# Attention phase: start offsets for the eviction and score-tile semaphores, and the waits that count them

A Trainium2 kernel in raw Bass, reviewed for correctness before it was run.

## The reference

~~~python
import numpy as np
import jax
import jax.numpy as jnp
def _softmax(x, axis=-1):
    return jax.nn.softmax(x, axis=axis)
def _gelu(x):
    return jax.nn.gelu(x, approximate=True)
def _silu(x):
    return jax.nn.silu(x)
def _sigmoid(x):
    return jax.nn.sigmoid(x)
def _layernorm(x, axis=-1, eps=1e-05):
    m = jnp.mean(x, axis=axis, keepdims=True)
    v = jnp.var(x, axis=axis, keepdims=True)
    return (x - m) / jnp.sqrt(v + eps)
def _scatter_add(tgt, idx, src, axis=0):
    return tgt.at[idx].add(src)
def _segment_sum(src, seg, n):
    return jax.ops.segment_sum(src, seg, n)
kernel_name = 'mk_macaron_d1_jaxref_r8_70c780'
def setup_inputs(seed: int=0):
    np.random.seed(seed)
    _w = jnp.asarray
    def _L0_attn_setup():
        import jax, jax.numpy as jnp
        import numpy as np
        HEADS = 16
        def _binarize(W):
            alpha = jnp.mean(jnp.abs(W), axis=tuple(range(1, W.ndim)), keepdims=True)
            B = W + jax.lax.stop_gradient(jnp.sign(W) - W)
            return alpha * B
        def _binlinear(x, W, b):
            Wb = _binarize(W)
            return jnp.einsum('btc,oc->bto', x, Wb) + b
        key = jax.random.key(seed)
        ks = jax.random.split(key, 9)
        dim = 128
        B, T = (4, 256)
        inp = {'x': jax.random.normal(ks[0], (B, T, dim), jnp.float32), 'Wq': jax.random.normal(ks[1], (dim, dim), jnp.float32) * 0.02, 'bq': jax.random.normal(ks[2], (dim,), jnp.float32) * 0.02, 'Wk': jax.random.normal(ks[3], (dim, dim), jnp.float32) * 0.02, 'bk': jax.random.normal(ks[4], (dim,), jnp.float32) * 0.02, 'Wv': jax.random.normal(ks[5], (dim, dim), jnp.float32) * 0.02, 'bv': jax.random.normal(ks[6], (dim,), jnp.float32) * 0.02, 'Wp': jax.random.normal(ks[7], (dim, dim), jnp.float32) * 0.02, 'bp': jax.random.normal(ks[8], (dim,), jnp.float32) * 0.02}
        return inp
    _L0_attn_in = _L0_attn_setup()
    def _L0_ffn_setup():
        import jax, jax.numpy as jnp
        import numpy as np
        DIM = 128
        DEPTH = 2
        HEADS = 8
        DIM_HEAD = 64
        WINDOW = 64
        INNER = HEADS * DIM_HEAD
        HID = int(DIM * 4 * 2 / 3)
        B, N = (2, 1024)
        QK_SCALE = 8.0
        def shift_token(t):
            t1, t2 = jnp.split(t, 2, axis=-1)
            t2 = jnp.pad(t2, ((0, 0), (1, 0), (0, 0)))[:, :-1]
            return jnp.concatenate([t1, t2], axis=-1)
        def l2norm(t):
            return t / jnp.clip(jnp.linalg.norm(t, axis=-1, keepdims=True), 1e-12)
        def rotate_half(x):
            x1, x2 = jnp.split(x, 2, axis=-1)
            return jnp.concatenate([-x2, x1], axis=-1)
        def rotary_xpos(q, k):
            n = q.shape[-2]
            half_idx = jnp.arange(0, DIM_HEAD, 2, dtype=jnp.float32)
            inv_freq = 1.0 / 10000.0 ** (half_idx / DIM_HEAD)
            t = jnp.arange(n, dtype=jnp.float32)
            freqs = t[:, None] * inv_freq[None, :]
            freqs = jnp.concatenate([freqs, freqs], axis=-1)
            base = (half_idx + 0.4 * DIM_HEAD) / (1.4 * DIM_HEAD)
            power = (t - n // 2) / float(WINDOW // 2)
            scale = base[None, :] ** power[:, None]
            scale = jnp.concatenate([scale, scale], axis=-1)
            cos, sin = (jnp.cos(freqs), jnp.sin(freqs))
            q = q * cos * scale + rotate_half(q) * sin * scale
            k = k * cos / scale + rotate_half(k) * sin / scale
            return (q, k)
        def local_attention(q, k, v):
            b, h, n, d = q.shape
            w = n // WINDOW
            bq = q.reshape(b, h, w, WINDOW, d) * QK_SCALE
            bk = k.reshape(b, h, w, WINDOW, d)
            bv = v.reshape(b, h, w, WINDOW, d)
            def look_around(t):
                p = jnp.pad(t, ((0, 0), (0, 0), (1, 0), (0, 0), (0, 0)))
                return jnp.concatenate([p[:, :, :w], p[:, :, 1:]], axis=3)
            bk, bv = (look_around(bk), look_around(bv))
            bt = jnp.arange(n).reshape(w, WINDOW)
            btp = jnp.pad(bt, ((1, 0), (0, 0)), constant_values=-1)
            btk = jnp.concatenate([btp[:w], btp[1:]], axis=1)
            sim = jnp.einsum('bhwid,bhwjd->bhwij', bq, bk)
            i = bt[:, :, None]
            j = btk[:, None, :]
            mask = (i < j) | (i > j + WINDOW) | (j == -1)
            sim = jnp.where(mask, -jnp.finfo(sim.dtype).max, sim)
            attn = jax.nn.softmax(sim, axis=-1)
            out = jnp.einsum('bhwij,bhwjd->bhwid', attn, bv)
            return out.reshape(b, h, n, d)
        def _layer(x, wqkv, qs, ksc, wo, lg, lb, w1, b1, w2, b2):
            b, n, _ = x.shape
            h = shift_token(x)
            qkv = h @ wqkv
            q, k, v = jnp.split(qkv, 3, axis=-1)
            to_heads = lambda t: t.reshape(b, n, HEADS, DIM_HEAD).transpose(0, 2, 1, 3)
            q, k, v = (to_heads(q), to_heads(k), to_heads(v))
            q = l2norm(q) * qs
            k = l2norm(k) * ksc
            q, k = rotary_xpos(q, k)
            o = local_attention(q, k, v)
            o = o.transpose(0, 2, 1, 3).reshape(b, n, INNER)
            x = x + o @ wo
            h = shift_token(x)
            mu = h.mean(-1, keepdims=True)
            var = h.var(-1, keepdims=True)
            h = (h - mu) / jnp.sqrt(var + 1e-05) * lg + lb
            h = h @ w1 + b1
            a, g = jnp.split(h, 2, axis=-1)
            h = a * jax.nn.gelu(g, approximate=False)
            x = x + h @ w2 + b2
            return x
        key = jax.random.key(seed)
        ks = jax.random.split(key, 6)
        return {'x': jax.random.normal(ks[0], (B, N, DIM), jnp.float32), 'wqkv': jax.random.normal(ks[1], (DEPTH, DIM, 3 * INNER), jnp.float32) * 0.02, 'q_scale': jnp.ones((DEPTH, DIM_HEAD), jnp.float32), 'k_scale': jnp.ones((DEPTH, DIM_HEAD), jnp.float32), 'wo': jax.random.normal(ks[2], (DEPTH, INNER, DIM), jnp.float32) * 0.02, 'ln_g': jnp.ones((DEPTH, DIM), jnp.float32), 'ln_b': jnp.zeros((DEPTH, DIM), jnp.float32), 'w1': jax.random.normal(ks[3], (DEPTH, DIM, 2 * HID), jnp.float32) * 0.02, 'b1': jnp.zeros((DEPTH, 2 * HID), jnp.float32), 'w2': jax.random.normal(ks[4], (DEPTH, HID, DIM), jnp.float32) * 0.02, 'b2': jnp.zeros((DEPTH, DIM), jnp.float32)}
    _L0_ffn_in = _L0_ffn_setup()
    _d = {'L0_attn_x': _L0_attn_in['x'], 'L0_attn_Wq': _L0_attn_in['Wq'], 'L0_attn_bq': _L0_attn_in['bq'], 'L0_attn_Wk': _L0_attn_in['Wk'], 'L0_attn_bk': _L0_attn_in['bk'], 'L0_attn_Wv': _L0_attn_in['Wv'], 'L0_attn_bv': _L0_attn_in['bv'], 'L0_attn_Wp': _L0_attn_in['Wp'], 'L0_attn_bp': _L0_attn_in['bp'], 'L0_ffn_wqkv': _L0_ffn_in['wqkv'], 'L0_ffn_q_scale': _L0_ffn_in['q_scale'], 'L0_ffn_k_scale': _L0_ffn_in['k_scale'], 'L0_ffn_wo': _L0_ffn_in['wo'], 'L0_ffn_ln_g': _L0_ffn_in['ln_g'], 'L0_ffn_ln_b': _L0_ffn_in['ln_b'], 'L0_ffn_w1': _L0_ffn_in['w1'], 'L0_ffn_b1': _L0_ffn_in['b1'], 'L0_ffn_w2': _L0_ffn_in['w2'], 'L0_ffn_b2': _L0_ffn_in['b2']}
    _x0 = _d['L0_attn_x']
    _d['L0_attn_x'] = jax.random.normal(jax.random.fold_in(jax.random.key(seed), 1), (4, 1024, 128), dtype=_x0.dtype)
    del _x0
    return _d
def reference(L0_attn_x, L0_attn_Wq, L0_attn_bq, L0_attn_Wk, L0_attn_bk, L0_attn_Wv, L0_attn_bv, L0_attn_Wp, L0_attn_bp, L0_ffn_wqkv, L0_ffn_q_scale, L0_ffn_k_scale, L0_ffn_wo, L0_ffn_ln_g, L0_ffn_ln_b, L0_ffn_w1, L0_ffn_b1, L0_ffn_w2, L0_ffn_b2):
    def _L0_attn_ref(x, Wq, bq, Wk, bk, Wv, bv, Wp, bp):
        import jax, jax.numpy as jnp
        import numpy as np
        HEADS = 16
        def _binarize(W):
            alpha = jnp.mean(jnp.abs(W), axis=tuple(range(1, W.ndim)), keepdims=True)
            B = W + jax.lax.stop_gradient(jnp.sign(W) - W)
            return alpha * B
        def _binlinear(x, W, b):
            Wb = _binarize(W)
            return jnp.einsum('btc,oc->bto', x, Wb) + b
        B, T, C = x.shape
        H = HEADS
        Dh = C // H
        scale = Dh ** (-0.5)
        def split_heads(t):
            return t.reshape(B, T, H, Dh).transpose(0, 2, 1, 3)
        q = split_heads(_binlinear(x, Wq, bq))
        k = split_heads(_binlinear(x, Wk, bk))
        v = split_heads(_binlinear(x, Wv, bv))
        att = jnp.einsum('bhtd,bhsd->bhts', q, k) * scale
        att = jax.nn.softmax(att, axis=-1)
        y = jnp.einsum('bhts,bhsd->bhtd', att, v)
        y = y.transpose(0, 2, 1, 3).reshape(B, T, C)
        return _binlinear(y, Wp, bp)
    def _L0_ffn_ref(x, wqkv, q_scale, k_scale, wo, ln_g, ln_b, w1, b1, w2, b2):
        import jax, jax.numpy as jnp
        import numpy as np
        DIM = 128
        DEPTH = 2
        HEADS = 8
        DIM_HEAD = 64
        WINDOW = 64
        INNER = HEADS * DIM_HEAD
        HID = int(DIM * 4 * 2 / 3)
        B, N = (2, 1024)
        QK_SCALE = 8.0
        def shift_token(t):
            t1, t2 = jnp.split(t, 2, axis=-1)
            t2 = jnp.pad(t2, ((0, 0), (1, 0), (0, 0)))[:, :-1]
            return jnp.concatenate([t1, t2], axis=-1)
        def l2norm(t):
            return t / jnp.clip(jnp.linalg.norm(t, axis=-1, keepdims=True), 1e-12)
        def rotate_half(x):
            x1, x2 = jnp.split(x, 2, axis=-1)
            return jnp.concatenate([-x2, x1], axis=-1)
        def rotary_xpos(q, k):
            n = q.shape[-2]
            half_idx = jnp.arange(0, DIM_HEAD, 2, dtype=jnp.float32)
            inv_freq = 1.0 / 10000.0 ** (half_idx / DIM_HEAD)
            t = jnp.arange(n, dtype=jnp.float32)
            freqs = t[:, None] * inv_freq[None, :]
            freqs = jnp.concatenate([freqs, freqs], axis=-1)
            base = (half_idx + 0.4 * DIM_HEAD) / (1.4 * DIM_HEAD)
            power = (t - n // 2) / float(WINDOW // 2)
            scale = base[None, :] ** power[:, None]
            scale = jnp.concatenate([scale, scale], axis=-1)
            cos, sin = (jnp.cos(freqs), jnp.sin(freqs))
            q = q * cos * scale + rotate_half(q) * sin * scale
            k = k * cos / scale + rotate_half(k) * sin / scale
            return (q, k)
        def local_attention(q, k, v):
            b, h, n, d = q.shape
            w = n // WINDOW
            bq = q.reshape(b, h, w, WINDOW, d) * QK_SCALE
            bk = k.reshape(b, h, w, WINDOW, d)
            bv = v.reshape(b, h, w, WINDOW, d)
            def look_around(t):
                p = jnp.pad(t, ((0, 0), (0, 0), (1, 0), (0, 0), (0, 0)))
                return jnp.concatenate([p[:, :, :w], p[:, :, 1:]], axis=3)
            bk, bv = (look_around(bk), look_around(bv))
            bt = jnp.arange(n).reshape(w, WINDOW)
            btp = jnp.pad(bt, ((1, 0), (0, 0)), constant_values=-1)
            btk = jnp.concatenate([btp[:w], btp[1:]], axis=1)
            sim = jnp.einsum('bhwid,bhwjd->bhwij', bq, bk)
            i = bt[:, :, None]
            j = btk[:, None, :]
            mask = (i < j) | (i > j + WINDOW) | (j == -1)
            sim = jnp.where(mask, -jnp.finfo(sim.dtype).max, sim)
            attn = jax.nn.softmax(sim, axis=-1)
            out = jnp.einsum('bhwij,bhwjd->bhwid', attn, bv)
            return out.reshape(b, h, n, d)
        def _layer(x, wqkv, qs, ksc, wo, lg, lb, w1, b1, w2, b2):
            b, n, _ = x.shape
            h = shift_token(x)
            qkv = h @ wqkv
            q, k, v = jnp.split(qkv, 3, axis=-1)
            to_heads = lambda t: t.reshape(b, n, HEADS, DIM_HEAD).transpose(0, 2, 1, 3)
            q, k, v = (to_heads(q), to_heads(k), to_heads(v))
            q = l2norm(q) * qs
            k = l2norm(k) * ksc
            q, k = rotary_xpos(q, k)
            o = local_attention(q, k, v)
            o = o.transpose(0, 2, 1, 3).reshape(b, n, INNER)
            x = x + o @ wo
            h = shift_token(x)
            mu = h.mean(-1, keepdims=True)
            var = h.var(-1, keepdims=True)
            h = (h - mu) / jnp.sqrt(var + 1e-05) * lg + lb
            h = h @ w1 + b1
            a, g = jnp.split(h, 2, axis=-1)
            h = a * jax.nn.gelu(g, approximate=False)
            x = x + h @ w2 + b2
            return x
        for l in range(DEPTH):
            x = _layer(x, wqkv[l], q_scale[l], k_scale[l], wo[l], ln_g[l], ln_b[l], w1[l], b1[l], w2[l], b2[l])
        return x
    x = L0_attn_x
    x = x + 0.5 * _L0_ffn_ref(_layernorm(x, axis=-1), L0_ffn_wqkv, L0_ffn_q_scale, L0_ffn_k_scale, L0_ffn_wo, L0_ffn_ln_g, L0_ffn_ln_b, L0_ffn_w1, L0_ffn_b1, L0_ffn_w2, L0_ffn_b2)
    x = x + _L0_attn_ref(_layernorm(x, axis=-1), L0_attn_Wq, L0_attn_bq, L0_attn_Wk, L0_attn_bk, L0_attn_Wv, L0_attn_bv, L0_attn_Wp, L0_attn_bp)
    x = x + 0.5 * _L0_ffn_ref(_layernorm(x, axis=-1), L0_ffn_wqkv, L0_ffn_q_scale, L0_ffn_k_scale, L0_ffn_wo, L0_ffn_ln_g, L0_ffn_ln_b, L0_ffn_w1, L0_ffn_b1, L0_ffn_w2, L0_ffn_b2)
    return x
_drawn_inputs = setup_inputs
def setup_inputs(seed=0):
    import zlib
    import numpy as np
    out = dict(_drawn_inputs(seed))
    spreads = {'L0_ffn_q_scale': (1.0, 0.6),
     'L0_ffn_k_scale': (1.0, 0.6),
     'L0_ffn_ln_g': (1.0, 0.6),
     'L0_ffn_ln_b': (0.0, 0.8),
     'L0_ffn_b1': (0.0, 0.8),
     'L0_ffn_b2': (0.0, 0.1)}
    factors = {'L0_attn_Wq': 8.0,
     'L0_attn_bq': 28.756,
     'L0_attn_Wk': 8.0,
     'L0_attn_bk': 64.0,
     'L0_attn_Wv': 8.0,
     'L0_attn_bv': 8.0,
     'L0_attn_Wp': 8.0,
     'L0_attn_bp': 4.052,
     'L0_ffn_wqkv': 3.361,
     'L0_ffn_wo': 3.327,
     'L0_ffn_w1': 5.291,
     'L0_ffn_w2': 5.212}
    for name, (base, spread) in spreads.items():
        noise = np.random.default_rng([zlib.crc32(name.encode()), seed]).standard_normal(out[name].shape)
        drawn = base * np.exp(spread * noise) if base else spread * noise
        out[name] = jnp.asarray(drawn.astype(out[name].dtype))
    for name, factor in factors.items():
        out[name] = (out[name] * factor).astype(out[name].dtype)
    return out
~~~

## The kernel before

This version passed the check below.

Parts that the change does not touch are left out, as marked.

~~~python
from contextlib import ExitStack
import numpy as np
import concourse.bass as bass
from concourse import mybir
FP32 = mybir.dt.float32
BF16 = mybir.dt.bfloat16
ALU = mybir.AluOpType
ACT = mybir.ActivationFunctionType
AX = mybir.AxisListType
P = 128
B, T, C = 4, 1024, 128
NT = T // P
LAYERS = 2
FH, FD, WIN = 8, 64, 64
PAIRS = FH // 2
INNER = FH * FD
HID = int(C * 4 * 2 / 3)
CH = 3
HC = -(-HID // CH)
QK_SCALE = 8.0
H, DH = 16, 8
QUADS = H // 4
PARTS = 3
KROWS = PARTS * PARTS * DH
MASKED = -1e30
def rotary_tables():
    half = np.arange(0, FD, 2, dtype=np.float32)
    inv = (np.float32(1.0) / np.float32(10000.0) ** (half / np.float32(FD))).astype(np.float32)
    t = np.arange(T, dtype=np.float32)
    freqs = (t[:, None] * inv[None, :]).astype(np.float32)
    freqs = np.concatenate([freqs, freqs], axis=-1)
    base = ((half + np.float32(0.4 * FD)) / np.float32(1.4 * FD)).astype(np.float32)
    power = ((t - T // 2) / np.float32(WIN // 2)).astype(np.float32)
    scale = (base[None, :].astype(np.float64) ** power[:, None]).astype(np.float32)
# ... lines 35 to 44 left out
C_END = C_MASK_K + 3 * 64
# ... lines 46 to 69 left out
def semaphore(nc, m, ctx, name):
    handle = ctx.enter_context(nc.semaphore(name))
# ... lines 72 to 78 left out
def setup_phase(nc, m, a):
    ctx = ExitStack()
    with ctx:
        def sb(name, shape, dt=FP32):
            return ctx.enter_context(nc.sbuf_tensor(name, shape, dt))
        def sem(name):
            return semaphore(nc, m, ctx, name)
# ... lines 86 to 201 left out
def layernorm_phase(nc, m, name, dst):
    N = B * T // 512
    ctx = ExitStack()
    with ctx:
        def sb(n, shape, dt=FP32):
            return ctx.enter_context(nc.sbuf_tensor(f"{name}_{n}", shape, dt))
        def sem(n):
            return semaphore(nc, m, ctx, f"{name}_{n}")
# ... lines 210 to 254 left out
def ffn_phase(nc, m, name):
    ctx = ExitStack()
    with ctx:
        def sb(n, shape, dt=FP32):
            return ctx.enter_context(nc.sbuf_tensor(f"{name}_{n}", shape, dt))
        def sem(n):
            return semaphore(nc, m, ctx, f"{name}_{n}")
# ... lines 262 to 323 left out
        def _(pe):
            for s in (qk_ready, v_ready, tr_ready, s_ready, st_ready, pv_ready, ot_ready):
                pe.sem_inc(s, B)
            for s in (wo_ready, cen_ready, var_ready, w2_ready):
                pe.sem_inc(s, 1)
            with pe.Fori(0, LAYERS) as l:
                with pe.Fori(0, NT) as t:
# ... lines 331 to 451 left out
        def _(act):
            for s in (sq_ready, v_evicted, rn_log, rn_ready, qk_evicted, p_ready, ot_evicted):
                act.sem_inc(s, B)
            for s in (csq_ready, lv_ready, rstd_ready):
                act.sem_inc(s, 1)
            act.wait_ge(zeroed, 1)
            with act.Fori(0, LAYERS) as l:
# ... lines 459 to 516 left out
        def _(dve):
            for s in (ss_ready, ssc_ready, rot_done, qkn_ready, max_ready, rd_ready, o_ready):
                dve.sem_inc(s, B)
            for s in (x1_done, h2_staged, hn_ready):
                dve.sem_inc(s, 1)
            dve.sem_inc(out_done, NT)
            with dve.Fori(0, LAYERS) as l:
                dve.wait_ge(w2_ready, l * NT + 1)
# ... lines 525 to 602 left out
        def _(pool):
            for s in (add_done, d_ready):
                pool.sem_inc(s, B)
            for b in range(B):
                nc.gpsimd.memset(q_pad[b][:, :, :, :], 0.0)
# ... lines 608 to 622 left out
        def _(sp):
            with sp.Fori(0, LAYERS) as l:
                with sp.Fori(0, NT) as t:
# ... lines 626 to 629 left out
                    sp.wait_ge(out_done, n.it + 1)
                    for half in range(2):
                        rows = slice(64 * half, 64 * half + 64)
                        sp.dma_start(hT[rows, :, :], m.xs[rows, bass.ds(l, 1), :, bass.ds(t * P + (1 - half), P)]
                                     .rearrange("p a b t -> p (a b) t")).then_inc(ht_staged, 16)
                    for b in range(B):
# ... lines 636 to 639 left out
                    for b in range(B):
                        sp.wait_ge(v_evicted, n.cur(b))
                        sp.dma_start(v_mix[b][0:64, :, :], v_cur[b][0:64, :, :]).then_inc(vmix_done[b], 16)
def binarise_phase(nc, m, a):
    ctx = ExitStack()
    with ctx:
        def sb(n, shape, dt=FP32):
            return ctx.enter_context(nc.sbuf_tensor(f"bin_{n}", shape, dt))
        def sem(n):
            return semaphore(nc, m, ctx, f"bin_{n}")
        w = sb("w", [P, 4, C])
        positive = sb("positive", [P, 4, C])
        neg_sign = sb("neg_sign", [P, 4, C])
        total = sb("total", [P, 4])
        loaded, summed, signs, scaled, turned = (sem(s) for s in ("loaded", "summed", "signs", "scaled", "turned"))
        ctx.enter_context(nc.allow_non_contiguous_dma(reason="a few columns of parameters"))
        block = ctx.enter_context(nc.Block())
        @block.sync
        def _(sp):
            for i, name in enumerate(("Wq", "Wk", "Wv", "Wp")):
                sp.dma_start(w[:, i, :], a["L0_attn_" + name]).then_inc(loaded, 16)
            for i, name in enumerate(("bq", "bk", "bp")):
                sp.dma_start(m.att_bias[:, i:i + 1], a["L0_attn_" + name].rearrange("(p a) -> p a", a=1)).then_inc(loaded, 16)
            sp.dma_start(m.bv_row[:, :], a["L0_attn_bv"].rearrange("(a n) -> a n", a=1).broadcast_to([P, C])).then_inc(loaded, 16)
            sp.wait_ge(loaded, 16 * 8)
        @block.vector
        def _(dve):
            dve.wait_ge(loaded, 16 * 8)
            nc.vector.tensor_reduce(total[:, :], w[:, :, :], AX.X, ALU.add, apply_absolute_value=True)
            nc.vector.tensor_scalar(positive[:, :, :], w[:, :, :], 0.0, None, ALU.is_gt).then_inc(summed, 1)
            dve.wait_ge(summed, 1)
            nc.vector.scalar_tensor_tensor(neg_sign[:, :, :], w[:, :, :], 0.0, positive[:, :, :],
                                           ALU.is_lt, ALU.subtract).then_inc(signs, 1)
            dve.wait_ge(signs, 1)
            for i in range(4):
                last = nc.vector.tensor_scalar(w[:, i, :], neg_sign[:, i, :], total[:, i:i + 1], -1.0 / C, ALU.mult, ALU.mult)
            last.then_inc(scaled, 1)
            dve.wait_ge(turned, 1)
            nc.vector.tensor_copy(m.att_w[:, :, :], m.bank[0][:, :].rearrange("p (i o) -> p i o", i=4))
        @block.tensor
        def _(pe):
            pe.wait_ge(scaled, 1)
            for i in range(4):
                last = nc.tensor.transpose(m.bank[0][:, i * P:(i + 1) * P], w[:, i, :], m.ident[:, :])
            last.then_inc(turned, 1)
def project_phase(nc, m, V, scratch):
    N = B * T // 512
    ctx = ExitStack()
    with ctx:
        def sb(n, shape, dt=FP32):
            return ctx.enter_context(nc.sbuf_tensor(f"prj_{n}", shape, dt))
        def sem(n):
            return semaphore(nc, m, ctx, f"prj_{n}")
        parts = sb("parts", [P, 2, PARTS, 512], BF16)
        rest = sb("rest", [P, 2, 512])
        qk_ready, part1, rest_ready, part2, part3, v_ready, v_done = (
            sem(s) for s in ("qk_ready", "part1", "rest_ready", "part2", "part3", "v_ready", "v_done"))
        stored = [sem(f"stored{i}") for i in range(2)]
        block = ctx.enter_context(nc.Block())
        def stream(n):
            return m.xs[:, 0, n // 2, 1 + (n % 2) * 512:1 + (n % 2 + 1) * 512]
        @block.tensor
        def _(pe):
            for u in range(2 * N):
                if u >= 4:
                    pe.wait_ge(rest_ready, u - 3)
                nc.tensor.matmul(m.bank[u % 4][:, :], m.att_w[:, u % 2, :], stream(u // 2),
                                 start=True, stop=True).then_inc(qk_ready, 1)
                if u % 2:
                    n = u // 2
                    if n >= 4:
                        pe.wait_ge(v_done, n - 3)
                    for i in range(4):
                        last = nc.tensor.matmul(m.bank[4 + n % 4][:, i * P:(i + 1) * P], stream(n)[:, i * P:(i + 1) * P],
                                                m.att_w[:, 2, :], start=True, stop=True)
                    last.then_inc(v_ready, 1)
        @block.scalar
        def _(act):
            for u in range(2 * N):
                act.wait_ge(qk_ready, u + 1)
                if u >= 2:
                    act.wait_ge(stored[u % 2], 16 * PARTS * (u // 2))
                nc.scalar.activation(parts[:, u % 2, 0, :], m.bank[u % 4][:, :], ACT.Identity,
                                     bias=m.att_bias[:, u % 2:u % 2 + 1]).then_inc(part1, 1)
        @block.vector
        def _(dve):
            for u in range(2 * N):
                dve.wait_ge(part1, u + 1)
                if u >= 2:
                    dve.wait_ge(part3, u - 1)
                nc.vector.scalar_tensor_tensor(rest[:, u % 2, :], m.bank[u % 4][:, :], m.att_bias[:, u % 2:u % 2 + 1],
                                               parts[:, u % 2, 0, :], ALU.add, ALU.subtract).then_inc(rest_ready, 1)
                dve.wait_ge(rest_ready, u + 1)
                nc.vector.tensor_copy(parts[:, u % 2, 1, :], rest[:, u % 2, :]).then_inc(part2, 1)
                if u % 2:
                    n = u // 2
                    dve.wait_ge(v_ready, n + 1)
                    nc.vector.tensor_tensor(V[:, 4 * n:4 * n + 4, :], m.bank[4 + n % 4][:, :].rearrange("p (i o) -> p i o", i=4),
                                            m.bv_row[:, :].unsqueeze(1).broadcast_to([P, 4, C]), ALU.add).then_inc(v_done, 1)
        @block.gpsimd
        def _(pool):
            for u in range(2 * N):
                pool.wait_ge(part2, u + 1)
                nc.gpsimd.tensor_tensor(parts[:, u % 2, 2, :], rest[:, u % 2, :], parts[:, u % 2, 1, :],
                                        ALU.subtract).then_inc(part3, 1)
        @block.sync
        def _(sp):
            for u in range(2 * N):
                sp.wait_ge(part3, u + 1)
                n = u // 2
                for i in range(PARTS):
                    dst = scratch[u % 2, n // 2, i, :, :, (n % 2) * 512:(n % 2 + 1) * 512].rearrange("d h t -> h d t")
                    sp.dma_start(dst, parts[:, u % 2, i, :]).then_inc(stored[u % 2], 16)
            for which in range(2):
                sp.wait_ge(stored[which], 16 * PARTS * N)
LEAD = 12
UNITS = 64
STEPS = 16
SLOTS = 3
ROWS = 96
def attention_phase(nc, m, a, V, Y, scratch, m_scratch):
    ctx = ExitStack()
    with ctx:
        def sb(n, shape, dt=FP32):
            return ctx.enter_context(nc.sbuf_tensor(f"att_{n}", shape, dt))
        def sem(n):
            return semaphore(nc, m, ctx, f"att_{n}")
        Q = [sb(f"Q{s}", [ROWS, 4, T], BF16) for s in range(SLOTS)]
        K = [sb(f"K{s}", [ROWS, 4, T], BF16) for s in range(SLOTS)]
        vq = [sb(f"vq{s}", [P, NT, 4, DH + 1]) for s in range(SLOTS)]
        probs = [sb(f"probs{r}", [P, 4, 512]) for r in range(2)]
        neg_half = sb("neg_half", [P, 32, 2])
        neg_max = sb("neg_max", [P, 32])
        m_rows = sb("m_rows", [32, P], BF16)
        o_sb = sb("o_sb", [P, 2, 512])
        rden = sb("rden", [P, 2, 4, 4])
        (set_up, ring_filled, ring_freed, combined, rows_out, rows_in, e_filled, e_done, av_done,
         o_evicted, rd_ready, v_staged) = (sem(s) for s in (
             "set_up", "ring_filled", "ring_freed", "combined", "rows_out", "rows_in", "e_filled",
             "e_done", "av_done", "o_evicted", "rd_ready", "v_staged"))
        stack_in = [sem(f"stack_in{s}") for s in range(SLOTS)]
        LOADS = 2 * PARTS + 1
        block = ctx.enter_context(nc.Block())
        ring = m.bank[0:3]
        O = m.bank[7]
        def e_slot(e):
            return m.psum[:, 3 + 2 * e:5 + 2 * e, :]
        def ring_uses(ahead):
            uses = [[] for _ in range(STEPS + 1)]
            for u in range(UNITS):
                k = LEAD + u
                if ahead:
                    uses[u // 4].append(("max", 1 + k // UNITS, k % UNITS))
                    if k == UNITS - 1:
                        uses[u // 4].append(("rows", 1))
            uses[10].append(("out", 0))
            uses[STEPS].append(("out", 1))
            return uses
        USES = UNITS + 3
        BEFORE = UNITS + 1 + LEAD
        first_uses = [("max", 0, u) for u in range(UNITS)] + [("rows", 0)] + [("max", 1, u) for u in range(LEAD)]
        class Quad:
            def __init__(self, i, c):
                self.i, self.c = i, c
                self.n = i * SLOTS + c
            def slot(self, ahead=0):
                return (self.c + ahead) % SLOTS
            def stack(self, ahead):
                return self.i * (16 * LOADS) + 16 * LOADS * ((self.c + ahead) // SLOTS + 1)
            def ring(self, local):
                return self.i * (SLOTS * USES) + (BEFORE + self.c * USES + local + 1)
            def bank(self, local):
                return ring[(BEFORE + self.c * USES + local) % 3]
            def step(self, u):
                return self.i * (SLOTS * STEPS) + (self.c * STEPS + u + 1)
            def pairs(self, u, e):
                return self.i * (SLOTS * STEPS * 2) + ((self.c * STEPS + u) * 2 + e + 1)
            def half(self, qc):
                return self.i * (SLOTS * 2) + (self.c * 2 + qc + 1)
        def body(engine, turn):
            with engine.Fori(0, (B * QUADS - 1) // SLOTS) as i:
                for c in range(SLOTS):
                    turn(Quad(i, c), True)
            turn(Quad((B * QUADS - 1) // SLOTS, 0), False)
        @block.tensor
        def _(pe):
            def fill(use, q, bank, freed):
                if freed is not None:
                    pe.wait_ge(ring_freed, freed)
                if use[0] == "max":
                    _, ahead, u = use
                    h, qt, kc = u // 16, u // 2 % 8, u % 2
                    if u == 0:
                        pe.wait_ge(stack_in[q.slot(ahead)], q.stack(ahead))
                    last = nc.tensor.matmul(bank[:, :], Q[q.slot(ahead)][:, h, qt * P:(qt + 1) * P],
                                            K[q.slot(ahead)][:, h, kc * 512:(kc + 1) * 512], start=True, stop=True)
                elif use[0] == "rows":
                    pe.wait_ge(combined, q.n + use[1] + 1)
                    last = nc.tensor.transpose(bank[0:32, 0:P], neg_max[:, :], m.ident[:, :])
                else:
                    pe.wait_ge(o_evicted, q.half(use[1]))
                    for i in range(4):
                        last = nc.tensor.transpose(bank[:, i * P:(i + 1) * P], o_sb[:, use[1], i * P:(i + 1) * P], m.ident[:, :])
                last.then_inc(ring_filled, 1)
            pe.wait_ge(set_up, 2)
            start = Quad(0, 0)
            for k, use in enumerate(first_uses):
                fill(use, start, ring[k % 3], k - 2 if k >= 3 else None)
            def turn(q, ahead):
                uses = ring_uses(ahead)
                local = 0
                s = q.slot()
                pe.wait_ge(rows_in, q.n * 16 + 16)
                pe.wait_ge(v_staged, q.n + 1)
                def products(u):
                    qc, kt = u // NT, u % NT
                    if kt == 0:
                        pe.wait_ge(o_evicted, q.half(qc) - 1)
                    pe.wait_ge(e_done, q.pairs(u, 1) + 2)
                    for h in range(4):
                        last = nc.tensor.matmul(O[32 * h:32 * h + DH + 1, :], vq[s][:, kt, h, :], probs[u % 2][:, h, :],
                                                start=kt == 0, stop=kt == NT - 1)
                    last.then_inc(av_done, 1)
                for u in range(STEPS):
                    qc, kt = u // NT, u % NT
                    for e in range(2):
                        pe.wait_ge(e_done, q.pairs(u, e))
                        for h in (2 * e, 2 * e + 1):
                            last = nc.tensor.matmul(e_slot(e)[:, h % 2, :], K[s][:, h, kt * P:(kt + 1) * P],
                                                    Q[s][:, h, qc * 512:(qc + 1) * 512], start=True, stop=True)
                        last.then_inc(e_filled, 1)
                    for k, use in enumerate(uses[u]):
                        if k == 2 and u:
                            products(u - 1)
                        fill(use, q, q.bank(local), q.ring(local) - 3)
                        local += 1
                    if len(uses[u]) < 3 and u:
                        products(u - 1)
                products(STEPS - 1)
                for use in uses[STEPS]:
                    fill(use, q, q.bank(local), q.ring(local) - 3)
                    local += 1
            body(pe, turn)
        @block.scalar
        def _(act):
            def turn(q, ahead):
                def evict(qc):
                    act.wait_ge(av_done, q.step(NT * qc + NT - 1) + 2)
                    act.wait_ge(rd_ready, q.half(qc))
                    nc.scalar.activation(o_sb[:, qc, :], O[:, :], ACT.Copy).then_inc(o_evicted, 1)
                for u in range(STEPS):
                    for e in range(2):
                        act.wait_ge(e_filled, q.pairs(u, e))
                        if e == 0:
                            act.wait_ge(av_done, q.step(u))
                        nc.scalar.activation(probs[u % 2][:, 2 * e:2 * e + 2, :], e_slot(e), ACT.Exp,
                                             scale=float(DH) ** -0.5).then_inc(e_done, 1)
                    if u == NT:
                        evict(0)
                evict(1)
            act.sem_inc(e_done, 2)
            act.sem_inc(av_done, 2)
            act.sem_inc(rd_ready, 2)
            body(act, turn)
        @block.vector
        def _(dve):
            def drain(use, q, bank, filled):
                dve.wait_ge(ring_filled, filled)
                if use[0] == "max":
                    _, ahead, u = use
                    h, qt, kc = u // 16, u // 2 % 8, u % 2
                    last = nc.vector.tensor_reduce(neg_half[:, h * 8 + qt, kc:kc + 1], bank[:, :], AX.X, ALU.max, negate=True)
                elif use[0] == "rows":
                    last = nc.vector.tensor_copy(m_rows[:, :], bank[0:32, 0:P])
                else:
                    out = bank[:, :].rearrange("p (i g r) -> p i g r", i=4, g=4)
                    nc.vector.reciprocal(rden[:, use[1], :, :], out[:, :, :, DH]).then_inc(rd_ready, 1)
                    dve.wait_ge(rd_ready, q.half(use[1]) + 2)
                    b, j = q.n // QUADS, q.n % QUADS
                    dst = Y[:, bass.ds(b * NT + 4 * use[1], 4), bass.ds(j * 32, 32)].rearrange("p i (g d) -> p i g d", g=4)
                    last = nc.vector.tensor_tensor(dst, out[:, :, :, 0:DH], rden[:, use[1], :, :].unsqueeze(3).broadcast_to([P, 4, 4, DH]), ALU.mult)
                last.then_inc(ring_freed, 1)
            def combine(q, ahead, uses_done):
                dve.wait_ge(ring_freed, uses_done)
                nc.vector.tensor_tensor(neg_max[:, :], neg_half[:, :, 0], neg_half[:, :, 1], ALU.min).then_inc(combined, 1)
            def stage(q, ahead):
                k = q.n + ahead
                src = V[:, bass.ds(k // QUADS * NT, NT), bass.ds(k % QUADS * 32, 32)].rearrange("p t (h d) -> p t h d", h=4)
                nc.vector.tensor_copy(vq[q.slot(ahead)][:, :, :, 0:DH], src).then_inc(v_staged, 1)
            start = Quad(0, 0)
            for s in range(SLOTS):
                nc.vector.memset(vq[s][:, :, :, :], 1.0)
            nc.vector.memset(O[:, :], 0.0).then_inc(set_up, 1)
            dve.wait_ge(set_up, 2)
            stage(start, 0)
            for k, use in enumerate(first_uses):
                if use[0] == "rows":
                    combine(start, 0, k)
                drain(use, start, ring[k % 3], k + 1)
            def turn(q, ahead):
                local = 0
                if ahead:
                    stage(q, 1)
                for step in ring_uses(ahead):
                    for use in step:
                        if use[0] == "rows":
                            combine(q, 1, q.ring(local) - 1)
                        drain(use, q, q.bank(local), q.ring(local))
                        local += 1
            body(dve, turn)
        @block.gpsimd
        def _(pool):
            for s in range(SLOTS):
                nc.gpsimd.memset(Q[s][64:ROWS, :, :], 0.0)
                last = nc.gpsimd.memset(K[s][64:ROWS, :, :], 1.0)
            last.then_inc(set_up, 1)
        @block.sync
        def _(sp):
            def load(slot, b, j):
                for i in range(PARTS):
                    rows = slice(i * PARTS * DH, (i + 1) * PARTS * DH)
                    src_q = scratch_quad(0, b, j)[i:i + 1].broadcast_to([PARTS, DH, 4 * T])
                    src_k = scratch_quad(1, b, j)
                    sp.dma_start(Q[slot][rows, :, :].rearrange("p h t -> p (h t)"), src_q).then_inc(stack_in[slot], 16)
                    sp.dma_start(K[slot][rows, :, :].rearrange("p h t -> p (h t)"), src_k).then_inc(stack_in[slot], 16)
                sp.dma_start(Q[slot][KROWS:KROWS + 1, :, :].rearrange("p h t -> p (h t)"), a["zeros"].bitcast(BF16)).then_inc(stack_in[slot], 16)
            def scratch_quad(which, b, j):
                if isinstance(b, int):
                    v = scratch[which, b:b + 1, :, :, 4 * j:4 * j + 4, :]
                else:
                    v = scratch[which, bass.ds(b, 1), :, :, bass.ds(j * 4, 4), :]
                return v.rearrange("a i d h t -> (a i) d (h t)")
            def rows(count, slot, written):
                sp.wait_ge(ring_freed, written)
                sp.dma_start(m_scratch, m_rows[:, :]).then_inc(rows_out, 16)
                sp.wait_ge(rows_out, count * 16)
                sp.dma_start(Q[slot][KROWS:KROWS + 1, :, :].rearrange("p h t -> p (h t)"),
                             m_scratch.rearrange("(a r) q -> a (r q)", a=1)).then_inc(rows_in, 16)
            sp.wait_ge(set_up, 2)
            load(0, 0, 0)
            load(1, 0, 1)
            rows(1, 0, UNITS + 1)
            def turn(q, ahead):
                if not ahead:
                    return
                k = (q.n + 2) % (B * QUADS)
                sp.wait_ge(e_filled, q.n * (2 * STEPS))
                load(q.slot(2), k // QUADS, k % QUADS)
                order = [use[0] for step in ring_uses(True) for use in step]
                rows(q.n + 2, q.slot(1), q.ring(order.index("rows")))
            body(sp, turn)
def output_phase(nc, m, Y):
    N = B * T // 512
    ctx = ExitStack()
    with ctx:
        def sem(n):
            return semaphore(nc, m, ctx, f"outp_{n}")
        yT = ctx.enter_context(nc.sbuf_tensor("outp_yT", [P, 2, 512], FP32))
        turned, evicted, projected, added = (sem(s) for s in ("turned", "evicted", "projected", "added"))
        block = ctx.enter_context(nc.Block())
        @block.tensor
        def _(pe):
            for n in range(N + 1):
                if n < N:
                    if n >= 2:
                        pe.wait_ge(evicted, n - 1)
                    for i in range(4):
                        last = nc.tensor.transpose(m.bank[n % 2][:, i * P:(i + 1) * P], Y[:, 4 * n + i, :], m.ident[:, :])
                    last.then_inc(turned, 1)
                if n >= 1:
                    k = n - 1
                    pe.wait_ge(evicted, k + 1)
                    if k >= 2:
                        pe.wait_ge(added, k - 1)
                    nc.tensor.matmul(m.bank[2 + k % 2][:, :], m.att_w[:, 3, :], yT[:, k % 2, :],
                                     start=True, stop=True).then_inc(projected, 1)
        @block.scalar
        def _(act):
            for n in range(N):
                act.wait_ge(turned, n + 1)
                if n >= 2:
                    act.wait_ge(projected, n - 1)
                nc.scalar.activation(yT[:, n % 2, :], m.bank[n % 2][:, :], ACT.Copy).then_inc(evicted, 1)
        @block.vector
        def _(dve):
            for n in range(N):
                x = m.X[:, n * 512:(n + 1) * 512]
                dve.wait_ge(projected, n + 1)
                nc.vector.scalar_tensor_tensor(x, m.bank[2 + n % 2][:, :], m.att_bias[:, 2:3], x,
                                               ALU.add, ALU.add).then_inc(added, 1)
def store_phase(nc, m, a):
    ctx = ExitStack()
    with ctx:
        rows = ctx.enter_context(nc.sbuf_tensor("st_rows", [P, B * NT, C], FP32))
        back = semaphore(nc, m, ctx, "st_back")
        evicted = semaphore(nc, m, ctx, "st_evicted")
        stored = semaphore(nc, m, ctx, "st_stored")
        block = ctx.enter_context(nc.Block())
        N = B * NT // 4
        @block.tensor
        def _(pe):
            for n in range(N):
                if n >= 4:
                    pe.wait_ge(evicted, n - 3)
                for i in range(4):
                    last = nc.tensor.transpose(m.bank[n % 4][:, i * P:(i + 1) * P], m.X[:, (4 * n + i) * P:(4 * n + i + 1) * P], m.ident[:, :])
                last.then_inc(back, 1)
        @block.vector
        def _(dve):
            for n in range(N):
                dve.wait_ge(back, n + 1)
                nc.vector.tensor_copy(rows[:, 4 * n:4 * n + 4, :], m.bank[n % 4][:, :].rearrange("p (i c) -> p i c", i=4)).then_inc(evicted, 1)
        @block.sync
        def _(sp):
            for b in range(B):
                sp.wait_ge(evicted, (b + 1) * NT // 4)
                sp.dma_start(a["out"][b].rearrange("(t p) c -> p t c", p=P), rows[:, b * NT:(b + 1) * NT, :]).then_inc(stored, 16)
            sp.wait_ge(stored, 16 * B)
def build(nc, a):
    ctx = ExitStack()
    with ctx:
        m = Memory()
        def sb(name, shape, dt=FP32):
            return ctx.enter_context(nc.sbuf_tensor(name, shape, dt))
        m.w_cols = 512 + 2 * CH * HC + CH * P
        m.psum = ctx.enter_context(nc.psum_tensor("psum", [P, 8, 512], FP32))
        m.bank = [m.psum[:, i, :] for i in range(8)]
        m.X = sb("X", [P, B * T])
        m.xs = sb("xs", [P, 2, B, T + 1])
        m.wqkv = sb("wqkv", [P, LAYERS, 3 * INNER])
        m.w_all = sb("w_all", [P, LAYERS, m.w_cols])
        m.b1_all = sb("b1_all", [HC, LAYERS, 2 * CH])
        m.b2_all = sb("b2_all", [P, LAYERS])
        m.tab = sb("tab", [P, LAYERS * 2 * NT, 2 * FD])
        m.ident = sb("ident", [P, P])
        m.centre = sb("centre", [P, P])
        m.mean_ones = sb("mean_ones", [P, P])
        m.eps = sb("eps", [P, 1])
        m.ident_b = sb("ident_b", [P, P], BF16)
        m.id64 = sb("id64", [P, WIN])
        m.sel_w = sb("sel_w", [P, 2, P], BF16)
        m.mask_q = sb("mask_q", [P, 2, P], BF16)
        m.mask_k = sb("mask_k", [P, 3, WIN], BF16)
        scratch = nc.dram_tensor("qk_parts", (2, B, PARTS, DH, H, T), BF16, kind="Internal").ap()
        m_scratch = nc.dram_tensor("maxima", (32, P), BF16, kind="Internal").ap()
        def stream(n):
            return m.xs[:, 0, n // 2, 1 + (n % 2) * 512:1 + (n % 2 + 1) * 512]
        setup_phase(nc, m, a)
        clear_semaphores(nc, m)
        layernorm_phase(nc, m, "ln0", stream)
        clear_semaphores(nc, m)
        ffn_phase(nc, m, "f0")
        clear_semaphores(nc, m)
        layernorm_phase(nc, m, "ln1", stream)
        clear_semaphores(nc, m)
        with ExitStack() as branch:
            m.att_w, m.att_bias, m.bv_row, V, Y = (
                branch.enter_context(nc.sbuf_tensor(name, shape, FP32)) for name, shape in (
                    ("att_w", [P, 4, C]), ("att_bias", [P, 3]), ("bv_row", [P, C]),
                    ("V", [P, B * NT, C]), ("Y", [P, B * NT, C])))
            binarise_phase(nc, m, a)
            clear_semaphores(nc, m)
            project_phase(nc, m, V, scratch)
            clear_semaphores(nc, m)
            attention_phase(nc, m, a, V, Y, scratch, m_scratch)
            clear_semaphores(nc, m)
            output_phase(nc, m, Y)
            clear_semaphores(nc, m)
        layernorm_phase(nc, m, "ln2", stream)
        clear_semaphores(nc, m)
        ffn_phase(nc, m, "f1")
        clear_semaphores(nc, m)
        store_phase(nc, m, a)
def host_constants():
    return {"rot": rotary_tables(), "consts": constants(), "zeros": np.zeros((1, 4 * T // 2), np.float32)}
INPUTS = ("L0_attn_x", "L0_attn_Wq", "L0_attn_bq", "L0_attn_Wk", "L0_attn_bk", "L0_attn_Wv", "L0_attn_bv",
          "L0_attn_Wp", "L0_attn_bp", "L0_ffn_wqkv", "L0_ffn_q_scale", "L0_ffn_k_scale", "L0_ffn_wo",
          "L0_ffn_ln_g", "L0_ffn_ln_b", "L0_ffn_w1", "L0_ffn_b1", "L0_ffn_w2", "L0_ffn_b2")
def kernel(**inputs):
    import concourse.bacc as bacc
    from concourse.bass_utils import run_bass_kernel_spmd
    nc = bacc.Bacc("TRN2", target_bir_lowering=False, num_devices=1)
    arrays = {name: np.ascontiguousarray(inputs[name]) for name in INPUTS}
    arrays.update(host_constants())
    a = {name: nc.dram_tensor(f"in_{name}", v.shape, mybir.dt.from_np(v.dtype), kind="ExternalInput").ap()
         for name, v in arrays.items()}
    a["out"] = nc.dram_tensor("out", (B, T, C), FP32, kind="ExternalOutput").ap()
    build(nc, a)
    r = run_bass_kernel_spmd(nc, [{f"in_{name}": v for name, v in arrays.items()}], core_ids=[0])
    return r.results[0]["out"]
~~~

## The change

The change removes the waits for zero at the start of the attention pipeline. The scalar engine gives `o_evicted` and `e_filled` one free increment each before its loop, as it already does for `e_done`, `av_done` and `rd_ready`. Every wait on the two semaphores then rises by one, so each wait is for at least one and means the same number of real evictions or filled score tiles as before.

~~~diff
--- before.py
+++ after.py
@@ -836,9 +836,9 @@
                 elif use[0] == "rows":
                     pe.wait_ge(combined, q.n + use[1] + 1)
                     last = nc.tensor.transpose(bank[0:32, 0:P], neg_max[:, :], m.ident[:, :])
                 else:
-                    pe.wait_ge(o_evicted, q.half(use[1]))
+                    pe.wait_ge(o_evicted, q.half(use[1]) + 1)
                     for i in range(4):
                         last = nc.tensor.transpose(bank[:, i * P:(i + 1) * P], o_sb[:, use[1], i * P:(i + 1) * P], m.ident[:, :])
                 last.then_inc(ring_filled, 1)
             pe.wait_ge(set_up, 2)
@@ -853,9 +853,9 @@
                 pe.wait_ge(v_staged, q.n + 1)
                 def products(u):
                     qc, kt = u // NT, u % NT
                     if kt == 0:
-                        pe.wait_ge(o_evicted, q.half(qc) - 1)
+                        pe.wait_ge(o_evicted, q.half(qc))
                     pe.wait_ge(e_done, q.pairs(u, 1) + 2)
                     for h in range(4):
                         last = nc.tensor.matmul(O[32 * h:32 * h + DH + 1, :], vq[s][:, kt, h, :], probs[u % 2][:, h, :],
                                                 start=kt == 0, stop=kt == NT - 1)
@@ -888,9 +888,9 @@
                     act.wait_ge(rd_ready, q.half(qc))
                     nc.scalar.activation(o_sb[:, qc, :], O[:, :], ACT.Copy).then_inc(o_evicted, 1)
                 for u in range(STEPS):
                     for e in range(2):
-                        act.wait_ge(e_filled, q.pairs(u, e))
+                        act.wait_ge(e_filled, q.pairs(u, e) + 1)
                         if e == 0:
                             act.wait_ge(av_done, q.step(u))
                         nc.scalar.activation(probs[u % 2][:, 2 * e:2 * e + 2, :], e_slot(e), ACT.Exp,
                                              scale=float(DH) ** -0.5).then_inc(e_done, 1)
@@ -899,8 +899,10 @@
                 evict(1)
             act.sem_inc(e_done, 2)
             act.sem_inc(av_done, 2)
             act.sem_inc(rd_ready, 2)
+            act.sem_inc(o_evicted, 1)
+            act.sem_inc(e_filled, 1)
             body(act, turn)
         @block.vector
         def _(dve):
             def drain(use, q, bank, filled):
@@ -982,9 +984,9 @@
             def turn(q, ahead):
                 if not ahead:
                     return
                 k = (q.n + 2) % (B * QUADS)
-                sp.wait_ge(e_filled, q.n * (2 * STEPS))
+                sp.wait_ge(e_filled, q.n * (2 * STEPS) + 1)
                 load(q.slot(2), k // QUADS, k % QUADS)
                 order = [use[0] for step in ring_uses(True) for use in step]
                 rows(q.n + 2, q.slot(1), q.ring(order.index("rows")))
             body(sp, turn)
~~~

## The check

The check is the build for the chip, then a run in the instruction-level simulator with its race detector on. The run must end, and the outputs must be finite and agree with the reference within bounds. The ways it can end:

A. it passes
B. a data race: two accesses to the same memory (SBUF, PSUM or DRAM) that nothing orders, a PSUM bank conflict among them
C. a semaphore race: a wait that different increments can meet, or an increment or clear that is not ordered with a wait and can change what the wait sees
D. deadlock or hang: instructions wait on each other for ever, whether the build finds the cycle, the simulator stops, or the run times out
E. NaN or inf turns up in an output or on the way
F. wrong values: finite, but they differ from the reference by more than the check allows
G. a read of memory that was never written or still holds another tile's data, or an access out of bounds
H. the build refuses the kernel: no space, an operand or instruction that the hardware rules do not allow, or a check of the builder such as low-precision accumulation
I. the chip stops the program with an error

## The review, before the run

Only two semaphores change. Shapes, layouts, dtypes, PSUM banks and arithmetic stay as in the version that passed.

**`o_evicted`.** The scalar engine alone increments it: `act.sem_inc(o_evicted, 1)`, then one increment per `evict`. The tensor engine alone waits on it.
- `products` at `kt == 0` waits for `q.half(qc)` = 2n + qc + 1. Less the free one, this is 2n + qc evictions, as before.
- The "out" transposes wait for `q.half(use[1]) + 1`, which is 2n + qc + 2. This is again the old requirement.
- There is a single incrementer, and its `sem_inc` stands before all its real increments, so the order is total. Safe.

**`e_filled`, counts.** The tensor engine adds 32 per quad and the scalar engine adds 1.
- The scalar wait is `q.pairs(u, e) + 1`. For the first tile that is 2, which needs the free increment and the first real fill. The free one precedes this wait in program order, so `probs` cannot be computed early.
- The sync wait is `q.n * (2 * STEPS) + 1`: 1, 33, 65 and so on. At n = 1 it means all 32 fills of quad 0, so reloading slot 0 stays behind the last read of `Q[0]` and `K[0]`.
- No wait on either semaphore was left unshifted, and the total is 513. There is no new deadlock, because the free increments depend on nothing.

**`e_filled`, order of the two incrementers.** Two engines now increment it, and sync, which is neither of them, also waits on it.
- The tensor engine's first fill needs `pe.wait_ge(e_done, q.pairs(u, e))`, which is `e_done >= 1`. `act.sem_inc(e_done, 2)` meets that.
- On the scalar engine that line stands before `act.sem_inc(e_filled, 1)`. After it sees `e_done`, the tensor engine need not have seen the free `e_filled`.
- The second fill needs `e_done >= 2`, which the same line meets.
- The other waits ahead of the first fill are `set_up`, `stack_in`, `ring_freed`, `combined`, `rows_in` and `v_staged`. They come from vector, gpsimd, sync or DMA, and none comes from the scalar engine after its `e_filled` line.
- So the free increment and the first two fills are unordered.

Sync waits for `e_filled >= 1` at n = 0. The scalar engine's free increment or the tensor engine's first fill can meet it. In practice the free one arrives far earlier, because the first fill waits on `rows_in`, a DMA that sync issues just before. That is timing and not an ordering edge. The fill is not ordered after sync's wait either, since that DMA precedes the wait.

At n ≥ 1 there is no ambiguity. The third fill needs `e_done >= 3`, which is the scalar engine's first exp and comes after the free increment.

**The old free increments by comparison.**
- `av_done`: the first real increment comes from `products(0)`, which waits for `e_done >= 4`. That is two exps after the free line, so it is ordered.
- `rd_ready`: the vector engine's first increment follows the "out" transpose, which waits on an eviction. That too is after the free line.
- `e_done` has one incrementer, and its free line stands before all its real increments.

Every earlier free increment is therefore ordered before the real ones. The new one on `e_filled` is the first that is not. Issuing it from the tensor engine, or placing it before the `e_done` line, would have closed this.

**Data hazards.** Sync's n = 0 wait guards the first load of slot 2. Its only earlier writers are the gpsimd memsets, which `sp.wait_ge(set_up, 2)` covers. It has no earlier readers, so whichever increment meets the wait, no bytes are at risk. The old wait there was for zero. Values, NaN and unwritten reads are unaffected.

**Build.** The waits are the same register expressions plus a constant, and `sem_inc` is already used this way. `clear_semaphores` runs after the phase as before.

**Least trusted place:** `sp.wait_ge(e_filled, q.n * (2 * STEPS) + 1)` at n = 0, against `act.sem_inc(e_filled, 1)` and the tensor engine's first `then_inc(e_filled, 1)`. The outcome depends on whether the detector reports unordered increments around a wait when the run itself was benign.

Chances: A 33%, B 3%, C 58%, D 2%, E 0.5%, F 1%, G 0.5%, H 1.5%, I 0.5%.

Forecast: C

## The result

The version failed with a semaphore race.

~~~text
SemaphoreRace: PE (I-2233) increments semaphore 198:att_e_filled from 1 to 2 and is not ordered after SP (I-7561)'s wait for it >= 1, which can be met by Activation (I-4033) (incremented it to 1) and also by this update: on hardware the wait may pass after either.
~~~

## The repair

A later version passed the same check. Against the failing version:

~~~diff
--- before.py
+++ after.py
@@ -883,31 +883,30 @@
         @block.scalar
         def _(act):
             def turn(q, ahead):
                 def evict(qc):
                     act.wait_ge(av_done, q.step(NT * qc + NT - 1) + 2)
                     act.wait_ge(rd_ready, q.half(qc))
                     nc.scalar.activation(o_sb[:, qc, :], O[:, :], ACT.Copy).then_inc(o_evicted, 1)
                 for u in range(STEPS):
                     for e in range(2):
-                        act.wait_ge(e_filled, q.pairs(u, e) + 1)
+                        act.wait_ge(e_filled, q.pairs(u, e))
                         if e == 0:
                             act.wait_ge(av_done, q.step(u))
                         nc.scalar.activation(probs[u % 2][:, 2 * e:2 * e + 2, :], e_slot(e), ACT.Exp,
                                              scale=float(DH) ** -0.5).then_inc(e_done, 1)
                     if u == NT:
                         evict(0)
                 evict(1)
             act.sem_inc(e_done, 2)
             act.sem_inc(av_done, 2)
             act.sem_inc(rd_ready, 2)
             act.sem_inc(o_evicted, 1)
-            act.sem_inc(e_filled, 1)
             body(act, turn)
         @block.vector
         def _(dve):
             def drain(use, q, bank, filled):
                 dve.wait_ge(ring_filled, filled)
                 if use[0] == "max":
                     _, ahead, u = use
                     h, qt, kc = u // 16, u // 2 % 8, u % 2
                     last = nc.vector.tensor_reduce(neg_half[:, h * 8 + qt, kc:kc + 1], bank[:, :], AX.X, ALU.max, negate=True)
@@ -979,19 +978,19 @@
                              m_scratch.rearrange("(a r) q -> a (r q)", a=1)).then_inc(rows_in, 16)
             sp.wait_ge(set_up, 2)
             load(0, 0, 0)
             load(1, 0, 1)
             rows(1, 0, UNITS + 1)
             def turn(q, ahead):
                 if not ahead:
                     return
                 k = (q.n + 2) % (B * QUADS)
-                sp.wait_ge(e_filled, q.n * (2 * STEPS) + 1)
+                sp.wait_ge(ring_freed, q.ring(-1))
                 load(q.slot(2), k // QUADS, k % QUADS)
                 order = [use[0] for step in ring_uses(True) for use in step]
                 rows(q.n + 2, q.slot(1), q.ring(order.index("rows")))
             body(sp, turn)
 def output_phase(nc, m, Y):
     N = B * T // 512
     ctx = ExitStack()
     with ctx:
         def sem(n):
~~~

## Which parts matter

Each of these was run through the same check:

- only the part of the repair at lines 892 to 892 (from `act.wait_ge(e_filled, q.pairs(u, e) + 1)`) of the failing version: failed with a data race ("PsumBankConflict: PSUM bank conflict (core 0): PE WRITE(psum) and the earlier Activation READ(psum) both use PSUM bank 3, partitions 0-31, and nothing orders them: the earlier instruction is Activation instruction #838 and engine PE is only synchronized with Activation instructions through #837. Two engines may not access one 2048-byte PSUM bank within the same 32-partition quadrant at the same time, reads included and whether or not their bytes overlap (here partitions 0-127 on Activation and 0-127 on PE): the bank is one single-ported RAM per partition")
- only the part of the repair at lines 904 to 904 (from `act.sem_inc(e_filled, 1)`) of the failing version: deadlocked ("DeadlockException: Deadlock detected! / simulate(): machine quiescent with 23 timeline(s) still parked — deadlock: /   core 0 I-2753: parked on DeviceAcquire { device: Engine { engine: PE, component: WAIT_STAGE }, role: OTHER, parts: DeviceParts { mask: 65535, mode: 0 } }")
- only the part of the repair at lines 988 to 988 (from `sp.wait_ge(e_filled, q.n * (2 * STEPS) + 1)`) of the failing version: passed the check

## Why

**The fault.** Two lines of the change act together. `act.sem_inc(e_filled, 1)` makes the scalar engine a second incrementer of `e_filled`, which only the tensor engine incremented before. `sp.wait_ge(e_filled, q.n * (2 * STEPS) + 1)` raises sync's first wait, at n = 0, from zero to one.

**How the message comes about.**
- The wait "for it >= 1" can only be sync's at n = 0, because its later waits are for 33, 65 and so on.
- The scalar engine adds its single free increment, 0 to 1. The tensor engine's step "from 1 to 2" is therefore its first score fill, u = 0, e = 0 of quad 0.
- That fill waits for `e_done >= 1`. `act.sem_inc(e_done, 2)` meets this, and it stands before the free `e_filled` on the scalar engine. The fill is thus not ordered after the free increment.
- The fill is not ordered after sync's wait either. It needs `rows_in`, whose DMA sync issues in `rows(1, 0, UNITS + 1)`, before the wait. No other wait ahead of the fill depends on anything sync does after its wait.

Either increment can meet the wait, and the tool reports exactly that.

**What removes it.** Changing line 988 alone passed. Sync then waits with `sp.wait_ge(ring_freed, q.ring(-1))`, for 77 + 67n freed ring uses. In the code shown only the vector engine increments `ring_freed`. That leaves the scalar engine as the only waiter on `e_filled`, and its own free increment precedes its waits in program order. Its first wait, for 2, is then always met by the first fill.

This is a cure and not a silencing. The new wait still protects the reload. The last ring use of quad n−1 is `("out", 1)`, which the tensor engine issues after every score fill of that quad. When it has been freed, the last reads of that quad's `Q` and `K` slot are over. The wait is a little stricter than the old one.

**The other two repair lines.** They take the `e_filled` offset back out. They are not needed for the pass, and each failed when run alone.
- **Line 892 alone.** The free increment stays but the scalar wait drops to `q.pairs(u, e)`, which is 1 for the first tile. The free increment meets it, so an exp may read a score tile before it is filled. This fits the reported conflict on PSUM bank 3, the first bank of `e_slot(0)`.
- **Line 904 alone.** The raised waits stay but the increment is gone. In quad 0 the tensor engine makes 32 fills and then reaches `products(STEPS - 1)`, which waits for `e_done >= 34`, that is 32 exps. The scalar engine is at its 32nd exp, which waits for `e_filled >= 33`. The 33rd fill belongs to the next quad and comes after those products in the tensor engine's code, so each waits for the other. Of the 23 parked timelines the message names one, a tensor-engine instruction that could not get the wait stage; the position comes from this count.

The `o_evicted` lines stay in the passing version and have no part in the failure.

**Not settled.** No run shows whether moving the free increment ahead of `act.sem_inc(e_done, 2)`, or issuing it from the tensor engine, would pass.

## On a chip

In this code the race does no harm that can be found. The ambiguous wait at n = 0 guards only the first load of slot 2, which has no earlier reader and whose earlier memsets are covered by `sp.wait_ge(set_up, 2)`; from n = 1 on, the third fill needs a real exp, so the free increment is already counted. This rests on reading the code; no chip run is shown.

## The review in hindsight

The review forecast C and named the place the tool named. The deciding step was: "After it sees `e_done`, the tensor engine need not have seen the free `e_filled`." It looked at what the first fill really waits for, and at where that increment stands relative to the new one on the scalar engine.

It then noted that sync waits for 1 at n = 0 and that the fill's `rows_in` DMA is issued before that wait. With the deciding step, this gives the two missing orderings behind the message: the fill against the free increment, and the fill against sync's wait. Comparing `av_done` and `rd_ready` showed that there the free increments are ordered before the real ones.

It also stressed that sync is neither of the two incrementers. The run of line 988 alone supports this: the two unordered increments remain there, and the check passes once sync no longer waits on `e_filled`.

One sentence claims more than is known: "Issuing it from the tensor engine, or placing it before the `e_done` line, would have closed this." Neither was run, and the repair moved sync's wait to `ring_freed` instead.

## What to carry to other kernels

When an engine gives a semaphore a free increment, list every other engine that increments it and every engine that waits on it. For each wait whose value the free increment or a real one could reach, find the line that orders the two, or that orders one of them with the wait. The line order of several free increments matters: a consumer released by the first has not necessarily seen the later ones. A free increment and its raised waits form one unit: undoing one side alone gave a PSUM bank conflict in one run and a deadlock in another.
